# A change to a kernel

A Trainium2 kernel in raw Bass. Each change is traced through the code before it is run; then its result is given, and at the end why.

## The inputs

The reference program's inputs, by name, type and shape:

~~~text
x: float32 [8, 256, 512]
ctx_2048: float32 [8, 256, 512]
g_xattn: float32 [2]
g_ffn: float32 [2]
L0_xattn_w: float32 [512]
L0_xattn_u: float32 [512]
L0_ffn_W1: float32 [2048, 512]
L0_ffn_W2: float32 [512, 2048]
L0_ffn_W3: float32 [2048, 512]
L1_xattn_time_decay: float32 [512]
L1_xattn_time_first: float32 [512]
L1_ffn_gate_w: float32 [8, 512]
L1_ffn_w1: float32 [8, 1024, 512]
L1_ffn_w2: float32 [8, 512, 1024]
L1_ffn_w3: float32 [8, 1024, 512]
~~~

## The kernel

This version passes the check below. Parts that the changes do not touch are left out, as marked.

~~~python
# ... lines 1 to 3 stand in the diff
F32 = mybir.dt.float32
F16 = mybir.dt.float16
I32 = mybir.dt.int32
ALU = mybir.AluOpType
ACT = mybir.ActivationFunctionType
AX = mybir.AxisListType.X
P = 128
BATCH, T, D = 8, 256, 512
TOK = BATCH * T
NT = 512
NG = TOK // NT
NB = NT // T
C = D // P
W = C * NT
H = 2048
J = H // P
E, I = 8, 1024
IC = I // P
TILES = NT // P
EPS = 1e-5
# ... lines 24 to 29 stand in the diff
LIST = E * TOK + SPARE + P
EXPERT = 2 * C * I + IC * D
ADD, SUB, MUL, MAXO = ALU.add, ALU.subtract, ALU.mult, ALU.max
BRANCHES = [("pre", 0)]
for _g in range(NG):
    if _g + 1 < NG:
        BRANCHES.append(("pre", _g + 1))
    if _g >= 1:
# ... lines 38 to 53 stand in the diff
    with ctx:
        def sb(name, shape, dt):
            return ctx.enter_context(nc.sbuf_tensor(name, shape, dt))
        def sem(name):
            return ctx.enter_context(nc.semaphore(name))
        xn_rows = nc.dram_tensor("xn_rows", (TOK, D), F32).ap()
        x3_rows = nc.dram_tensor("x3_rows", (TOK, D), F32).ap()
        row_list = nc.dram_tensor("row_list", (LIST, 1), I32).ap()
        y_rows = nc.dram_tensor("y_rows", (SLOTS * P, D), F32).ap()
# ... lines 63 to 65 left out
        w1s = w16[:, 0:n1].rearrange("p (s c h) -> p s c h", s=2, c=C)
        w3s = w16[:, n1:2 * n1].rearrange("p (s c h) -> p s c h", s=2, c=C)
        w2s = w16[:, 2 * n1:2 * n1 + 2 * J * D].rearrange("p (s j d) -> p s j d", s=2, j=J)
        X = sb("X", [P, 3, C, NT], F32)
        V = sb("V", [P, W], F32)
        K = sb("K", [P, W], F32)
        E1 = sb("E1", [P, W], F32)
        E2 = sb("E2", [P, W], F32)
# ... lines 74 to 81 stand in the diff
        nm = sb("nm", [P, 2, C], F32)
        um = sb("um", [P, 2, C], F32)
        gn = sb("gn", [P, 4], F32)
# ... lines 85 to 90 stand in the diff
        tris = sb("tris", [P, P], F16)
        ones1 = sb("ones1", [P, P], F16)
# ... lines 93 to 116 left out
        starts = sb("starts", [P, E], I32)
        PS = ctx.enter_context(nc.psum_tensor("PS", [P, 8, NT], F32))
# ... lines 119 to 125 stand in the diff
            lg_done tr_done xt_done raw_done tvar_done tr0_done xn_done x3_out xn_out d_done ex_done
            asg_done rank_done pos_done scat_done cum_done count_done table_done
            idx_in rows_in xT_done xT_used up_done act_done slot_down aT_done aT_used y_out
# ... lines 129 to 135 stand in the diff
        ysto = [sem(f"y_store{n}") for n in range(2)]
        c_x3 = [sem(f"c_x3_{n}") for n in range(2)]
        c_y = [sem(f"c_y_{n}") for n in range(2)]
        c_st = [sem(f"c_st_{n}") for n in range(2)]
        xg = lambda g: X[:, g % 3, :, :].rearrange("p c n -> p (c n)")
        ch = lambda t, c: t[:, c * NT:(c + 1) * NT]
        seq = lambda t: t[:, :].rearrange("p (a t) -> p a t", t=T)
        later = lambda t: seq(t)[:, :, 1:T]
        before = lambda t: seq(t)[:, :, 0:T - 1]
# ... lines 145 to 170 stand in the diff
        posts_before = lambda b: sum(kind == "post" for kind, _ in BRANCHES[:b])
        grow = [SPs[:, n * D:(n + 1) * D] for n in range(2)]
        xTt = [SPs[:, (2 + n) * D:(3 + n) * D].rearrange("p (c n) -> p c n", c=C) for n in range(2)]
        sil = [K[:, 0:I], K[:, I:2 * I]]
        aTt = [SQs[:, n * I:(n + 1) * I].rearrange("p (c n) -> p c n", c=IC) for n in range(2)]
        yt = [V[:, n * D:(n + 1) * D] for n in range(2)]
        idxt = sb("idxt", [P, 2], I32)
        cx3 = [E1[:, n * D:(n + 1) * D] for n in range(2)]
        cy = [[E2[:, (2 * n + k) * D:(2 * n + k + 1) * D] for k in range(2)] for n in range(2)]
        @blockv.sync
        def _(sp):
            def load_v(b):
                if b >= 1:
                    sp.wait_ge(s["v_used"], b)
# ... lines 185 to 191 stand in the diff
            sp.dma_start(vec[:, :, :], vecs).then_inc(s["hot_in"], 16)
            sp.dma_start(gn[:, :], gains).then_inc(s["hot_in"], 16)
# ... lines 194 to 207 stand in the diff
            for b in range(1, len(BRANCHES)):
                load_v(b)
                kind, g = BRANCHES[b]
                if kind == "pre" and g + 1 < 3:
                    load_x(g + 1)
                if kind == "post":
                    sp.wait_ge(s["xt_done"], TILES * (g + 1))
                    sp.dma_start(x3_rows[g * NT:(g + 1) * NT, :].rearrange("(i p) d -> p i d", p=P), cn(E1[:, :])).then_inc(s["x3_out"], 16)
                    if g + 3 < NG:
                        load_x(g + 3)
                    sp.wait_ge(s["xn_done"], g + 1)
                    sp.dma_start(xn_rows[g * NT:(g + 1) * NT, :].rearrange("(i p) d -> p i d", p=P), cn(K[:, :])).then_inc(s["xn_out"], 16)
            sp.wait_ge(s["down_done"], NG * J)
            wreg = weights[:, :].rearrange("p (b n) -> p b n", b=2)
            sp.wait_ge(s["table_done"], 1)
            for e in range(E):
                if e >= 1:
                    sp.wait_ge(wl, 32 * e)
                if e >= 2:
                    first = sp.value_load(starts[0:1, e - 2:e - 1], min_val=1, max_val=SLOTS + 1)
                    sp.wait_ge(s["slot_down"], first)
                sp.dma_start(wreg[:, e % 2, 0:2 * C * I], e13[e, :, :]).then_inc(wl, 16)
                sp.dma_start(wreg[:, e % 2, 2 * C * I:EXPERT], e2[e, :, :]).then_inc(wl, 16)
            x3v = x3_rows.rearrange("(i p) d -> i p d", p=P)
            outv = out.rearrange("(i p) d -> i p d", p=P)
            def load_x3(i):
                if i >= 2:
                    sp.wait_ge(c_st[i % 2], 16 * (i // 2))
                sp.dma_start(cx3[i % 2], x3v[i, :, :]).then_inc(c_x3[i % 2], 16)
            sp.wait_ge(s["x3_out"], 16 * NG)
            load_x3(0)
            load_x3(1)
            for i in range(TOK // P):
                sp.wait_ge(s["c_out"], i + 1)
                sp.dma_start(outv[i, :, :], cx3[i % 2]).then_inc(c_st[i % 2], 16)
                if i + 2 < TOK // P:
                    load_x3(i + 2)
            for n in range(2):
                sp.wait_ge(c_st[n], 16 * (TOK // P // 2))
        @blockv.gpsimd
        def _(gp):
            chain = [0]
            def link(ins):
                chain[0] += 1
# ... lines 252 to 271 stand in the diff
                gp.wait_ge(s["e2_done"], b + 1)
                gp.tensor_tensor(K[:, :], E1[:, :], V[:, :], MUL).then_inc(s["ev1_done"], 1)
                gp.wait_ge(s["q_done"], b + 1)
                gp.wait_ge(s["ev1_done"], b + 1)
                gp.tensor_tensor(E1[:, :], E2[:, :], V[:, :], MUL).then_inc(s["ev2_done"], 1)
            def scatter(g):
                gp.wait_ge(s["list_zero"], 16)
                gp.wait_ge(s["pos_done"], g + 1)
                gp.wait_ge(s["const_in"], 16 * len(CONSTS))
                for i in range(g * TILES, (g + 1) * TILES):
# ... lines 282 to 301 stand in the diff
            gp.wait_ge(s["wkv_done"], len(BRANCHES))
            def first_row(i):
# ... lines 304 to 338 left out
        def _(act):
            chain = [0]
            def link(ins):
                chain[0] += 1
                ins.then_inc(s["achain"], 1)
                act.wait_ge(s["achain"], chain[0])
# ... lines 345 to 363 stand in the diff
                    ins = act.activation(w2s[:, 0, 4 * a + jj, :], bank(OUT0 + a), ACT.Copy, scale=float(H) ** -0.5)
                ins.then_inc(s["had_hi"], 1)
            def run(kind, g, step):
# ... lines 367 to 373 stand in the diff
                        act.wait_ge(s["wkv_done"], b + 1)
                    else:
                        if b >= 1:
                            act.wait_ge(s["wkv_done"], b)
                        if kind == "pre":
                            act.wait_ge(x_in[g % 3], 16 * (g // 3 + 1))
# ... lines 380 to 386 stand in the diff
                    act.activation(M_, bank(S0), ACT.Copy)
# ... lines 388 to 396 stand in the diff
                elif step == "exps":
                    n = norm_index(kind, g, 0)
                    act.wait_ge(s["k_done"], n + 1)
                    for c in range(C):
                        ins = act.activation(ch(E1, c), ch(K, c), ACT.Exp, bias=nm[:, layer, c:c + 1])
                    ins.then_inc(s["e1_done"], 1)
# ... lines 403 to 409 stand in the diff
                    act.activation(later(E2), later(E2), ACT.Exp, scale=-1.0).then_inc(s["rec_done"], 1)
                elif step == "rows":
                    for i in range(TILES):
                        act.wait_ge(s["tr_done"], TILES * g + i + 1)
                        act.activation(E1[:, i * D:(i + 1) * D], bank(S0 + i % 2), ACT.Copy).then_inc(s["xt_done"], 1)
                elif step == "gate":
                    act.wait_ge(s["tvar_done"], g + 1)
                    link(act.activation(rt[:, 0, :], mv[:, :, 1], ACT.Ln, bias=eps[:, 0:1]))
                    act.activation(rt[:, 0, :], rt[:, 0, :], ACT.Exp, scale=-0.5).then_inc(s["tr0_done"], 1)
                    act.wait_ge(s["d_done"], g + 1)
                    act.activation(q[4][:, :, :], q[4][:, :, :], ACT.Exp, scale=-1.0)
                    act.activation(q[5][:, :, :], q[5][:, :, :], ACT.Exp, scale=-1.0).then_inc(s["ex_done"], 1)
            def chunk(g, j):
                n = J * g + j
# ... lines 424 to 426 left out
                link(act.activation(sg[:, j % 2, :], bank(ABANK), ACT.Exp, scale=-1.0 / (SW * SX)))
                link(act.activation(sg[:, j % 2, :], sg[:, j % 2, :], ACT.Ln, bias=one[:, 0:1]))
                act.activation(sg[:, j % 2, :], sg[:, j % 2, :], ACT.Exp, scale=-1.0).then_inc(s["sig_done"], 1)
                if n >= 2:
# ... lines 431 to 462 stand in the diff
                act.wait_ge(s["act_done"], i + 1)
                act.activation(sil[0], h1, ACT.Exp, scale=-1.0).then_inc(s["sig_steps"], 1)
                act.wait_ge(s["sig_steps"], 2 * i + 1)
                act.activation(sil[0], sil[0], ACT.Ln, bias=one[:, 0:1]).then_inc(s["sig_steps"], 1)
                act.wait_ge(s["sig_steps"], 2 * i + 2)
                act.activation(sil[0], sil[0], ACT.Exp, scale=-1.0).then_inc(s["sil_done"], 1)
                act.wait_ge(s["xT_done"], i + 2)
                act.activation(xTt[1 - par], bank(4).rearrange("p (c n) -> p c n", c=C), ACT.Copy).then_inc(s["xT_used"], 1)
                act.wait_ge(s["aT_done"], i + 1)
                if not (isinstance(i, int) and i == 0):
                    act.wait_ge(s["slot_down"], i)
                act.activation(aTt[par], aTp, ACT.Copy).then_inc(s["aT_used"], 1)
            aTp = PS[:, 5:7, :].rearrange("p b n -> p (b n)").rearrange("p (c n) -> p c n", c=IC)
            act.wait_ge(s["xn_out"], 16 * NG)
            act.wait_ge(s["xT_done"], 1)
            act.activation(xTt[0], bank(4).rearrange("p (c n) -> p c n", c=C), ACT.Copy).then_inc(s["xT_used"], 1)
# ... lines 479 to 483 left out
        def _(ve):
            chain = [0]
            def link(ins):
                chain[0] += 1
                ins.then_inc(s["vchain"], 1)
# ... lines 489 to 501 stand in the diff
            def newton(r, tmp, var, scale):
                link(ve.tensor_tensor(tmp, r, r, MUL))
                link(ve.scalar_tensor_tensor(tmp, var, EPS, tmp, ADD, MUL))
                link(ve.tensor_scalar(tmp, tmp, -0.5 * scale, 1.5 * scale, MUL, ADD))
                link(ve.tensor_tensor(tmp, tmp, r, MUL))
            def run(kind, g, step):
# ... lines 508 to 541 stand in the diff
                            t = slice(a * T, (a + 1) * T)
                            ins = ve.tensor_tensor_scan(dst[:, t], dec[:, layer, c:c + 1].to_broadcast([P, T]), src[:, t], 0.0, MUL, ADD)
                        last(ins)
                    ve.wait_ge(s["e1_done"], b + 1)
# ... lines 546 to 563 stand in the diff
                elif step == "rows":
                    ve.wait_ge(s["lg_done"], g + 1)
                    ve.tensor_copy(q[0][:, :, :], bank(S1)[:, 0:TILES * E].rearrange("p (i e) -> p i e", e=E)).then_inc(s["raw_done"], 1)
                    for i in range(TILES):
                        ve.wait_ge(s["xt_done"], TILES * g + i + 1)
                        link(ve.bn_stats(st[:, i, :], E1[:, i * D:(i + 1) * D]))
# ... lines 570 to 572 left out
                elif step == "gate":
                    ve.wait_ge(s["tr0_done"], g + 1)
                    newton(rt[:, 0, :], rt[:, 1, :], mv[:, :, 1], 1.0)
                    for i in range(TILES):
                        ins = ve.tensor_scalar(K[:, i * D:(i + 1) * D], E1[:, i * D:(i + 1) * D], mv[:, i, 0:1], rt[:, 1, i:i + 1], SUB, MUL)
# ... lines 578 to 593 left out
                    link(ve.scalar_tensor_tensor(ml, oh1, -3e38, lg, MUL, ADD))
                    top(ml, mx2, oh2)
                    tt(d1, wide_e(mx1), lg, SUB)
                    tt(d2, wide_e(mx2), ml, SUB)
# ... lines 598 to 602 left out
                    ve.tensor_tensor(f, oh1, oh2, ADD).then_inc(s["d_done"], 1)
                    ve.wait_ge(s["d_done"], g + 1)
                    for i in range(TILES):
                        link(ve.tensor_copy(a16[:, 1, i, :], cum[:, :]))
                        tt(cum[:, :], cum[:, :], q[8][:, i, :], ADD)
                    ve.tensor_copy(a16[:, 0, :, :], f).then_inc(s["asg_done"], 1)
                    ve.wait_ge(s["ex_done"], g + 1)
                    for k, (d, keep) in enumerate(((d1, keep1), (d2, keep2))):
                        tt(d, d, keep, MUL)
                        link(ve.tensor_reduce(sm, d, AX, ADD))
                        link(ve.reciprocal(sm, sm))
                        link(ve.tensor_scalar(mult[:, k, g * TILES:(g + 1) * TILES], sm, sc[:, 3:4], None, MUL))
                elif step == "rank":
# ... lines 616 to 619 left out
                    link(ve.tensor_tensor(f, rk, wide_i(ebs[:, :]), ADD))
                    for k, oh in enumerate((oh1, oh2)):
                        link(ve.tensor_tensor(tmp, oh, f, MUL))
                        link(ve.tensor_reduce(r4[3][:, :], tmp, AX, ADD))
# ... lines 624 to 628 left out
            def chunk(g, j):
                n = J * g + j
                ve.wait_ge(s["sig_done"], n + 1)
                ve.tensor_tensor(sg[:, j % 2, :], bank(ABANK), sg[:, j % 2, :], MUL).then_inc(s["s_done"], 1)
                ve.wait_ge(s["b_done"], n + 1)
                ve.wait_ge(s["s_done"], n + 1)
                ve.scalar_tensor_tensor(hid[:, j % 2, :], sg[:, j % 2, :], SH / (SW * SX) ** 2, bank(BBANK), MUL, MUL).then_inc(s["hid_done"], 1)
                ve.wait_ge(s["hh_done"], n + 1)
                ve.tensor_tensor(hs[:, j % 2, 1, :], hid[:, j % 2, :], hs[:, j % 2, 0, :], SUB).then_inc(s["hl_done"], 1)
            def resid(g):
                ve.wait_ge(s["down_done"], J * (g + 1))
                for c in range(C):
# ... lines 641 to 648 stand in the diff
            ve.wait_ge(s["gsum_ready"], 1)
            link(ve.tensor_copy(gsum[:, :], bank(S0)[:, 0:E]))
            ve.tensor_tensor(gw[:, :, :], gw[:, :, :], gsum[:, :].rearrange("p (o e) -> p o e", o=1).to_broadcast([P, C, E]), SUB).then_inc(s["gw_ready"], 1)
            for jj in range(4):
                ve.wait_ge(s["had_hi"], jj + 1)
                for a in range(4):
                    ins = ve.scalar_tensor_tensor(w2s[:, 1, 4 * a + jj, :], bank(OUT0 + a), float(H) ** -0.5, w2s[:, 0, 4 * a + jj, :], MUL, SUB)
                ins.then_inc(s["had_lo"], 1)
            for g in range(NG):
                if g >= 1:
# ... lines 659 to 670 stand in the diff
            wide16 = cnt[:, 0, :].rearrange("p (e o) -> p e o", o=1).to_broadcast([P, E, 16])
            link(ve.tensor_tensor(cmp16[:, :, :], wide16, blk[:, :].rearrange("p (o j) -> p o j", o=1).to_broadcast([P, E, 16]), ALU.is_gt))
            link(ve.tensor_reduce(cnt[:, 1, :], cmp16[:, :, :], AX, ADD))
            link(ve.memset(cnt[:, 3, :], 1.0))
            link(ve.tensor_tensor_scan(cnt[:, 2, :], cnt[:, 3, :], cnt[:, 1, :], 0.0, MUL, ADD))
            link(ve.tensor_scalar(cnt[:, 4, :], cnt[:, 2, :], 1.0, None, ADD))
# ... lines 677 to 680 left out
            link(ve.tensor_reduce(sl[:, 0, :], sle[:, :, :], AX, ADD))
            link(ve.tensor_tensor(sle[:, :, :], sle[:, :, :], cum3, MUL))
            link(ve.tensor_reduce(sl[:, 1, :], sle[:, :, :], AX, MAXO))
            link(ve.tensor_tensor(sl[:, 2, :], sno[:, :], sl[:, 1, :], SUB))
            link(ve.tensor_scalar(sl[:, 2, :], sl[:, 2, :], float(P), None, MUL))
            link(ve.scalar_tensor_tensor(sl[:, 2, :], sl[:, 0, :], float(TOK), sl[:, 2, :], MUL, ADD))
# ... lines 687 to 689 left out
            link(ve.tensor_scalar(sl[:, 3, :], sl[:, 0, :], 1.0, 32.0, ADD, MUL))
            link(ve.tensor_copy(table[:, 3, :], sl[:, 3, :]))
            link(ve.tensor_scalar(sl[:, 1, :], sl[:, 0, :], 1.0, None, ALU.is_equal))
            for e in range(3, E, 2):
                link(ve.scalar_tensor_tensor(sl[:, 1, :], sl[:, 0, :], float(e), sl[:, 1, :], ALU.is_equal, ADD))
            link(ve.tensor_scalar(sl[:, 1, :], sl[:, 1, :], float(EXPERT), None, MUL))
            link(ve.memset(cnt[:, 5, 0:1], 0.0))
            link(ve.tensor_scalar(cnt[:, 5, 1:E], cnt[:, 1, 0:E - 1], float(P), -float(TOK), MUL, ADD))
# ... lines 698 to 703 left out
            link(ve.tensor_reduce(cmp16[:, :, :].rearrange("p e j -> p (e j)")[:, 0:n2], posf[:, :, :], AX, ADD))
# ... lines 705 to 708 left out
            def hidden(i):
# ... lines 710 to 712 left out
                if not (isinstance(i, int) and i == 0):
# ... lines 714 to 734 left out
            for i in range(TOK // P):
                ve.wait_ge(c_x3[i % 2], 16 * (i // 2 + 1))
                ve.wait_ge(c_y[i % 2], 32 * (i // 2 + 1))
                link(ve.scalar_tensor_tensor(cx3[i % 2], cy[i % 2][0], mult[:, 0, i:i + 1], cx3[i % 2], MUL, ADD))
                ve.scalar_tensor_tensor(cx3[i % 2], cy[i % 2][1], mult[:, 1, i:i + 1], cx3[i % 2], MUL, ADD).then_inc(s["c_out"], 1)
        @blockv.tensor
        def _(te):
            PAIRS = ((0, 0), (0, 1), (1, 0))
            def run(kind, g, step):
                b = branch_index(kind, g)
                second = step.endswith("2")
# ... lines 746 to 753 stand in the diff
                    te.wait_ge(s["wkv_done"], b + 1)
                    te.wait_ge(s["gw_ready"], 1)
                    xv = X[:, g % 3, :, :]
                    for i in range(TILES):
                        for c in range(C):
                            ins = te.matmul(bank(S1)[:, i * E:(i + 1) * E], xv[:, c, i * P:(i + 1) * P], gw[:, c, :], start=(c == 0), stop=(c == C - 1))
                    ins.then_inc(s["lg_done"], 1)
                    for i in range(TILES):
                        if i == 1:
                            te.wait_ge(s["raw_done"], g + 1)
                        if i >= 2:
                            te.wait_ge(s["xt_done"], TILES * g + i - 1)
                        for c in range(C):
                            ins = te.transpose(bank(S0 + i % 2)[:, c * P:(c + 1) * P], xv[:, c, i * P:(i + 1) * P], idn[:, :])
# ... lines 768 to 779 stand in the diff
                        te.wait_ge(s[free], J * g + j)
                    for n, (a, b) in enumerate(PAIRS):
                        for c in range(C):
                            ins = te.matmul(bank(bk), w[:, a, c, bass.ds(j * P, P)], xs[:, g % 2, b, c, :],
                                            start=(n == 0 and c == 0), stop=(n == 2 and c == C - 1))
                    ins.then_inc(s[sem_], 1)
            def down(g, j, par):
                te.wait_ge(s["hl_done"], J * g + j + 1)
                first, last = isinstance(j, int) and j == 0, isinstance(j, int) and j == J - 1
                if first and g >= 1:
                    te.wait_ge(s["resid_done"], g)
                for c in range(C):
                    for n, (a, b) in enumerate(PAIRS):
                        ins = te.matmul(bank(OUT0 + c), w2s[:, a, j, c * P:(c + 1) * P], hs[:, par, b, :],
# ... lines 794 to 797 left out
            run("pre", 0, "sums")
            run("pre", 0, "sums2")
            te.wait_ge(s["gsum_ready"], 1)
# ... lines 801 to 807 stand in the diff
                for a in range(4):
                    for n, (k, half) in enumerate((k, half) for k in range(4) for half in range(2)):
                        sign = bin(a & k).count("1") % 2
# ... lines 811 to 816 stand in the diff
                up(g, 0)
# ... lines 818 to 832 stand in the diff
            load = lambda row, i, top: te.value_load(table[0:1, row, bass.ds(i, 1)], min_val=0, max_val=top)
            def rows_t(i, n, par):
                te.wait_ge(row_s[par], 16 * n)
                if not (isinstance(i, int) and i == 0):
                    te.wait_ge(s["xT_used"], i)
                for c in range(C):
                    ins = te.transpose(bank(4)[:, c * P:(c + 1) * P], grow[par][:, c * P:(c + 1) * P], idn[:, :])
                    if isinstance(i, int) and i == 0 and c == 0:
                        ins.then_inc(s["slot_down"], 1)
                ins.then_inc(s["xT_done"], 1)
            def experts_up(i, par):
# ... lines 844 to 847 left out
                for c in range(C):
                    for n in range(2 * I // NT):
                        ins = te.matmul(bank(n), xTt[par][:, c, :], weights[:, bass.ds(off + (2 * c * I + n * NT), NT)],
                                        start=(c == 0), stop=(c == C - 1))
                ins.then_inc(s["up_done"], 1)
            def experts_down(i, par):
# ... lines 854 to 856 left out
                for c in range(IC):
                    ins = te.matmul(bank(7), aTt[par][:, c, :], weights[:, bass.ds(off + (2 * C * I + c * D), D)],
                                    start=(c == 0), stop=(c == IC - 1))
                ins.then_inc(s["slot_down"], 1)
            def hidden_t(i):
                te.wait_ge(s["act_done"], i + 2)
                if not (isinstance(i, int) and i == 0):
# ... lines 864 to 867 left out
            def block(i, n, par):
                experts_up(i, par)
                rows_t(i + 1, n, 1 - par)
                if not (isinstance(i, int) and i == 0):
# ... lines 872 to 879 left out
def kernel(**inputs):
    import numpy as np
# ... lines 882 to 894 left out
    wide = lambda v, dt: np.broadcast_to(np.asarray(v, dt), (P, len(v)))
# ... lines 896 to 926 left out
~~~

## The check

Each version is built for the chip and then run in the instruction-level simulator with its race detector on. The run must end, and the outputs must be finite and agree with the reference within bounds. A version can fail by a data race, a semaphore race, a deadlock, NaN or inf, wrong values, a read of memory that it has not written, or a refusal by the build. The simulator fills memory that was never written with NaN and refuses most reads of bytes that still belong to an earlier tile. The race detector takes semaphore waits and drains, with what follows from them, as order. Queue order serves between TensorE's matmuls and transposes, except in the row-tile case below; on another engine it does not order a compute instruction's write after an earlier compute instruction's read, whatever the distance. It also counts as data races, when nothing orders them, two engines on one PSUM bank and 32-partition quadrant, reads included; two matmuls from different row tiles of one tiling mode into one bank and quadrant; and two Pool instructions in which different Q7 cores both read or both write the same 16 partitions, the cores being counted from each operand's start partition. A wait on an engine's compute instruction covers its earlier compute instructions. Most reads of SBUF or PSUM bytes last written under another tensor's name are refused, padding included.

## Change 1, to the kernel above

~~~diff
--- before.py
+++ after.py
@@ -1,3 +1,4 @@
+import math
 from contextlib import ExitStack
 import concourse.bass as bass
 from concourse import mybir
@@ -24,6 +25,7 @@
 JITTER2 = 0.02
 SW = 256.0
 SX = 64.0
+LN_SX = math.log(SX)
 SH = 16.0
 SLOTS = 2 * TOK // P + E - 1
 SPARE = (SLOTS - 2 * TOK // P) * P
@@ -38,16 +40,21 @@
         BRANCHES.append(("post", _g - 1))
 BRANCHES.append(("post", NG - 1))
 NORMS = [(k, g, i) for k, g in BRANCHES for i in range(2 if k == "pre" else 1)]
-PRE_STEPS = ["sums", "var", "norm", "exps", "mix", "sums2", "var2", "norm2"]
-POST_STEPS = ["sums", "var", "norm", "exps", "mix", "rows", "gate", "rank"]
+BESIDE = [[("pre", 1, "sums")], [("pre", 1, "norm")], [("pre", 1, "exps"), ("post", -2, "rank")], [("pre", 1, "scan")],
+          [("pre", 1, "den")], [("pre", 1, "mix")], [("pre", 1, "sums2")], [("pre", 1, "norm2")],
+          [("pre", 1, "low"), ("post", -1, "sums")], [("post", -1, "norm")], [("post", -1, "exps")],
+          [("post", -1, "scan")], [("post", -1, "den")], [("post", -1, "mix")], [("post", -1, "rows")],
+          [("post", -1, "gate")]]
+PROLOGUE = ["sums", ("w", 0), "norm", ("q", 0), ("w", 1), "exps", ("q", 1), ("w", 2), "scan", ("w", 3), ("q", 2), "den",
+            ("w", 4), "mix", ("q", 3), ("w", 5), "sums2", ("w", 6), "norm2", ("w", 7), "low"]
+EPILOGUE = [("post", NG - 1, s) for s in ("sums", "norm", "exps")] + [("post", NG - 2, "rank")] + \
+           [("post", NG - 1, s) for s in ("scan", "den", "mix", "rows", "gate", "rank")]
 def branch_index(kind, g):
     return BRANCHES.index((kind, g))
 def norm_index(kind, g, i):
     return NORMS.index((kind, g, i))
 def steps_beside(g, j):
-    if j < 8:
-        return ("pre", g + 1, PRE_STEPS[j]) if g + 1 < NG else None
-    return ("post", g - 1, POST_STEPS[j - 8]) if g >= 1 else None
+    return [(kind, g + d, step) for kind, d, step in BESIDE[j] if 0 <= g + d < NG]
 def build(nc, x_cm, ctx_cm, vecs, gains, w1t, w3t, w2t, gate_t, e13, e2, had, ones_mean, ident,
           tri, ones16, tok_id, ebase, desc, blocks, slot_no, out):
     ctx = ExitStack()
@@ -74,8 +81,9 @@
         SPs = sb("SPs", [P, W], F32)
         SQs = sb("SQs", [P, W], F32)
         xs = sb("xs", [P, 2, 2, C, NT], F16)
-        sg = sb("sg", [P, 2, NT], F32)
-        hid = sb("hid", [P, 2, NT], F32)
+        work = sb("work", [P, 4 * NT], F32)
+        sg = work[:, 0:2 * NT].rearrange("p (a n) -> p a n", a=2)
+        hid = work[:, 2 * NT:4 * NT].rearrange("p (a n) -> p a n", a=2)
         hs = sb("hs", [P, 2, 2, NT], F16)
         vec = sb("vec", [P, 4, C], F32)
         dec = sb("dec", [P, 2, C], F32)
@@ -85,6 +93,7 @@
         sc = sb("sc", [P, 4], F32)
         eps = sb("eps", [P, 1], F32)
         one = sb("one", [P, 1], F32)
+        lnsx = sb("lnsx", [P, 1], F32)
         hads = sb("hads", [P, 2, P], F16)
         onesm = sb("onesm", [P, P], F32)
         idn = sb("idn", [P, P], F32)
@@ -119,7 +128,7 @@
         bank = lambda n: PS[:, n, :]
         ABANK, BBANK, OUT0, S0, S1 = 0, 1, 2, 6, 7
         names = """const_in hot_in gains_th scal_ready decay_a dec_ready gsum_ready gmean_ready gw_ready zeroed
-            stage_scaled stage_bfly stage_hi stage_lo had_out had_hi had_lo zero_set list_zero
+            w_in w_hi w_lo q_bf q_hi q_lo xsum_done had_out had_hi had_lo zero_set list_zero
             v_in v_used sq_done sums_done stat_done msq_done var_done r0_done k_done xh_done xs_ready
             e1_done e2_done ev1_done ev2_done q_done den_done rec_done wkv_done
             a_done b_done sig_done s_done hid_done hh_done hl_done down_done out_done resid_done
@@ -129,7 +138,7 @@
             y_ready gathers g1_done sil_done sig_steps vchain achain gchain c_out""".split()
         s = {n: sem(n) for n in names}
         x_in = [sem(f"x_in{n}") for n in range(3)]
-        st_in = [sem(f"st_in{n}") for n in range(2)]
+        q_in = [sem(f"q_in{n}") for n in range(2)]
         wl = sem("expert_in")
         idx_s = [sem(f"idx_in{n}") for n in range(2)]
         row_s = [sem(f"rows_in{n}") for n in range(2)]
@@ -145,26 +154,15 @@
         wide = lambda t: t.rearrange("p (o n) -> p o n", o=1).to_broadcast([P, C, NT])
         cn = lambda t: t.rearrange("p (c n) -> p c n", c=C)
         M_, MSQ, VAR, RS = (E1[:, n * NT:(n + 1) * NT] for n in range(4))
-        stage = [X[:, 1 + n, :, :].rearrange("p c n -> p (c n)") for n in range(2)]
-        UNITS = 2 * C + 4
+        wstage = work[:, :]
+        qstage = [X[:, 1 + n, :, :].rearrange("p c n -> p (c n)") for n in range(2)]
+        qtmp = xs[:, 1, :, :, :].rearrange("p a c n -> p (a c n)").bitcast(F32)
+        NW, NQ = 2 * C, 4
+        def w_dst(u, half):
+            return (w1s, w3s)[u // C][:, half, u % C, :]
+        def q_dst(u, half):
+            return w2s[:, half, 4 * u:4 * u + 4, :].rearrange("p j d -> p (j d)")
         blockv = ctx.enter_context(nc.Block())
-        def unit_src(u):
-            if u < C:
-                return w1t[:, u, :]
-            if u < 2 * C:
-                return w3t[:, u - C, :]
-            j = 4 * (u - 2 * C)
-            return w2t[:, j:j + 4, :].rearrange("p j d -> p (j d)")
-        def unit_dst(u, half):
-            if u < C:
-                return w1s[:, half, u, :]
-            if u < 2 * C:
-                return w3s[:, half, u - C, :]
-            j = 4 * (u - 2 * C)
-            return w2s[:, half, j:j + 4, :].rearrange("p j d -> p (j d)")
-        unit_slot = lambda u: u % 2 if u < 2 * C else 0
-        def unit_loads(u):
-            return sum(unit_slot(v) == unit_slot(u) for v in range(u + 1))
         CONSTS = [(hads[:, :, :], had), (idn[:, :], ident), (tris[:, :], tri), (ones1[:, :], ones16),
                   (tid[:, :], tok_id), (ebs[:, :], ebase), (dsc[:, :], desc), (blk[:, :], blocks),
                   (sno[:, :], slot_no), (gw[:, :, :], gate_t)]
@@ -185,7 +183,7 @@
                 sp.dma_start(V[:, :], ctx_cm[BRANCHES[b][1], :, :]).then_inc(s["v_in"], 16)
             def load_x(g):
                 if g in (1, 2):
-                    sp.wait_ge(s["stage_lo"], UNITS)
+                    sp.wait_ge(s["q_lo"], NQ)
                 if g >= 3:
                     sp.wait_ge(s["tr_done"], TILES * (g - 2))
                 sp.dma_start(xg(g), x_cm[g, :, :]).then_inc(x_in[g % 3], 16)
@@ -194,14 +192,24 @@
             sp.dma_start(onesm[:, :], ones_mean).then_inc(s["hot_in"], 16)
             load_x(0)
             load_v(0)
+            def load_w(u):
+                if u >= 1:
+                    sp.wait_ge(s["w_lo"], u)
+                sp.dma_start(wstage, (w1t, w3t)[u // C][:, u % C, :]).then_inc(s["w_in"], 16)
+            def load_q(u):
+                if u >= 2:
+                    sp.wait_ge(s["q_lo"], u - 1)
+                sp.dma_start(qstage[u % 2], w2t[:, 4 * u:4 * u + 4, :].rearrange("p j d -> p (j d)")).then_inc(q_in[u % 2], 16)
+            load_w(0)
+            load_q(0)
+            load_q(1)
             for t, a in CONSTS:
                 sp.dma_start(t, a).then_inc(s["const_in"], 16)
-            for u in range(UNITS):
-                if u >= 1 and unit_slot(u) == 0 and u > 2 * C:
-                    sp.wait_ge(s["stage_lo"], u)
-                elif u >= 2:
-                    sp.wait_ge(s["stage_lo"], u - 1)
-                sp.dma_start(stage[unit_slot(u)], unit_src(u)).then_inc(st_in[unit_slot(u)], 16)
+            for item in [x for x in PROLOGUE if isinstance(x, tuple)]:
+                if item[0] == "w" and item[1] + 1 < NW:
+                    load_w(item[1] + 1)
+                if item[0] == "q" and item[1] + 2 < NQ:
+                    load_q(item[1] + 2)
             sp.wait_ge(s["zero_set"], 1)
             sp.dma_start(row_list.rearrange("(p n) o -> p (n o)", p=P), zero[:, :]).then_inc(s["list_zero"], 16)
             load_x(1)
@@ -252,20 +260,29 @@
                 ins.then_inc(s["gchain"], 1)
                 gp.wait_ge(s["gchain"], chain[0])
             gp.memset(zero[:, :], 0).then_inc(s["zero_set"], 1)
-            def split(u):
-                a = stage[unit_slot(u)]
-                gp.wait_ge(s["stage_scaled"], u + 1)
-                if u >= 2 * C:
-                    if u == 2 * C:
-                        gp.wait_ge(s["stage_lo"], u)
-                    b4 = stage[1].rearrange("p (b a d) -> p b a d", b=2, a=2)
-                    a4 = a.rearrange("p (b a d) -> p b a d", b=2, a=2)
-                    link(gp.tensor_tensor(b4[:, :, 0, :], a4[:, :, 0, :], a4[:, :, 1, :], ADD))
-                    link(gp.tensor_tensor(b4[:, :, 1, :], a4[:, :, 0, :], a4[:, :, 1, :], SUB))
-                    link(gp.tensor_tensor(a[:, 0:2 * D], stage[1][:, 0:2 * D], stage[1][:, 2 * D:4 * D], ADD))
-                    gp.tensor_tensor(a[:, 2 * D:4 * D], stage[1][:, 0:2 * D], stage[1][:, 2 * D:4 * D], SUB).then_inc(s["stage_bfly"], 1)
-                gp.wait_ge(s["stage_hi"], u + 1)
-                gp.tensor_tensor(unit_dst(u, 1), a, unit_dst(u, 0), SUB).then_inc(s["stage_lo"], 1)
+            def butterflies(u):
+                a = qstage[u % 2]
+                gp.wait_ge(q_in[u % 2], 16 * (u // 2 + 1))
+                b4 = qtmp.rearrange("p (b a d) -> p b a d", b=2, a=2)
+                a4 = a.rearrange("p (b a d) -> p b a d", b=2, a=2)
+                link(gp.tensor_tensor(b4[:, :, 0, :], a4[:, :, 0, :], a4[:, :, 1, :], ADD))
+                link(gp.tensor_tensor(b4[:, :, 1, :], a4[:, :, 0, :], a4[:, :, 1, :], SUB))
+                link(gp.tensor_tensor(a[:, 0:2 * D], qtmp[:, 0:2 * D], qtmp[:, 2 * D:4 * D], ADD))
+                gp.tensor_tensor(a[:, 2 * D:4 * D], qtmp[:, 0:2 * D], qtmp[:, 2 * D:4 * D], SUB).then_inc(s["q_bf"], 1)
+                gp.wait_ge(s["q_bf"], u + 1)
+            def xsum(kind, g, second):
+                b, n = branch_index(kind, g), norm_index(kind, g, int(second))
+                if b + second:
+                    gp.wait_ge(s["wkv_done"], b + second)
+                if n >= 1:
+                    gp.wait_ge(s["xsum_done"], n)
+                if kind == "pre" and not second:
+                    gp.wait_ge(x_in[g % 3], 16 * (g // 3 + 1))
+                if kind == "post":
+                    gp.wait_ge(s["resid_done"], g + 1)
+                xv = xg(g)
+                link(gp.tensor_tensor(E2[:, 0:2 * NT], xv[:, 0:2 * NT], xv[:, 2 * NT:4 * NT], ADD))
+                gp.tensor_tensor(E2[:, 2 * NT:3 * NT], E2[:, 0:NT], E2[:, NT:2 * NT], ADD).then_inc(s["xsum_done"], 1)
             def products(b):
                 gp.wait_ge(s["v_in"], 16 * (b + 1))
                 gp.wait_ge(s["e1_done"], b + 1)
@@ -282,20 +299,26 @@
                     for k in range(2):
                         gp.indirect_dma_start(row_list, bass.IndirectOffsetOnAxis(ap=pos[:, k, i:i + 1], axis=0),
                                               tid[:, i:i + 1], None).then_inc(s["scat_done"], 16)
-            for u in range(4):
-                split(u)
-            products(0)
-            for u in range(4, UNITS):
-                split(u)
+            def run(kind, g, step):
+                if step in ("sums", "sums2"):
+                    xsum(kind, g, step == "sums2")
+                if step == "exps":
+                    products(branch_index(kind, g))
+                if step == "rank":
+                    scatter(g)
+            run("pre", 0, "sums")
+            butterflies(0)
+            butterflies(1)
+            run("pre", 0, "exps")
+            butterflies(2)
+            butterflies(3)
+            run("pre", 0, "sums2")
             for g in range(NG):
                 for j in range(J):
-                    step = steps_beside(g, j)
-                    if step and step[2] == "exps":
-                        products(branch_index(step[0], step[1]))
-                    if step and step[2] == "rank":
-                        scatter(step[1])
-            products(branch_index("post", NG - 1))
-            scatter(NG - 1)
+                    for step in steps_beside(g, j):
+                        run(*step)
+            for step in EPILOGUE:
+                run(*step)
             gp.wait_ge(s["table_done"], 1)
             gp.wait_ge(s["scat_done"], 16 * 2 * TOK // P)
             gp.wait_ge(s["xn_out"], 16 * NG)
@@ -345,19 +368,16 @@
             act.wait_ge(s["hot_in"], 48)
             act.activation(gn[:, :], gn[:, :], ACT.Tanh).then_inc(s["gains_th"], 1)
             act.preload_act_table_set("natural_log_exp_and_others")
-            act.wait_ge(s["zeroed"], 2)
+            act.wait_ge(s["zeroed"], 3)
             link(act.activation(vec[:, 2, :], vec[:, 2, :], ACT.Exp))
             act.activation(dec[:, 0, :], vec[:, 0, :], ACT.Exp)
             act.activation(dec[:, 1, :], vec[:, 2, :], ACT.Exp, scale=-1.0).then_inc(s["dec_ready"], 1)
-            def scale_unit(u):
-                sl_ = unit_slot(u)
-                act.wait_ge(st_in[sl_], 16 * unit_loads(u))
-                act.activation(stage[sl_], stage[sl_], ACT.Copy, scale=SW).then_inc(s["stage_scaled"], 1)
-            def high_unit(u):
-                act.wait_ge(s["stage_scaled"], u + 1)
-                if u >= 2 * C:
-                    act.wait_ge(s["stage_bfly"], u - 2 * C + 1)
-                act.activation(unit_dst(u, 0), stage[unit_slot(u)], ACT.Copy).then_inc(s["stage_hi"], 1)
+            def w_high(u):
+                act.wait_ge(s["w_in"], 16 * (u + 1))
+                act.activation(w_dst(u, 0), wstage, ACT.Copy, scale=SW).then_inc(s["w_hi"], 1)
+            def q_high(u):
+                act.wait_ge(s["q_bf"], u + 1)
+                act.activation(q_dst(u, 0), qstage[u % 2], ACT.Copy, scale=SW).then_inc(s["q_hi"], 1)
             def had_high(jj):
                 act.wait_ge(s["had_out"], jj + 1)
                 for a in range(4):
@@ -367,7 +387,7 @@
                 b = branch_index(kind, g)
                 layer = 0 if kind == "pre" else 1
                 second = step.endswith("2")
-                if step in ("sums", "sums2", "var", "var2", "norm", "norm2"):
+                if step in ("sums", "sums2", "norm", "norm2"):
                     n = norm_index(kind, g, int(second))
                 if step in ("sums", "sums2"):
                     if second:
@@ -380,7 +400,7 @@
                         else:
                             act.wait_ge(s["resid_done"], g + 1)
                     act.activation(SPs[:, :], xg(g), ACT.Square).then_inc(s["sq_done"], 1)
-                elif step in ("var", "var2"):
+                elif step in ("norm", "norm2"):
                     if posts_before(b):
                         act.wait_ge(s["x3_out"], 16 * posts_before(b))
                     act.wait_ge(s["stat_done"], n + 1)
@@ -388,9 +408,9 @@
                     act.activation(MSQ, bank(S0), ACT.Square).then_inc(s["msq_done"], 1)
                     act.wait_ge(s["var_done"], n + 1)
                     link(act.activation(RS, VAR, ACT.Ln, bias=eps[:, 0:1]))
-                    act.activation(RS, RS, ACT.Exp, scale=-0.5).then_inc(s["r0_done"], 1)
-                elif step == "norm2":
-                    act.wait_ge(s["k_done"], n + 1)
+                    act.activation(RS, RS, ACT.Exp, scale=-0.5, **({"bias": lnsx[:, 0:1]} if second else {})).then_inc(s["r0_done"], 1)
+                elif step == "low":
+                    act.wait_ge(s["k_done"], norm_index(kind, g, 1) + 1)
                     if g >= 2:
                         act.wait_ge(s["b_done"], J * (g - 1))
                     act.activation(xs[:, g % 2, 0, :, :].rearrange("p c n -> p (c n)"), K[:, :], ACT.Copy).then_inc(s["xh_done"], 1)
@@ -403,7 +423,7 @@
                     for c in range(C):
                         ins = act.activation(ch(E2, c), ch(K, c), ACT.Exp, bias=um[:, layer, c:c + 1])
                     ins.then_inc(s["e2_done"], 1)
-                elif step == "mix":
+                elif step == "den":
                     act.wait_ge(s["den_done"], b + 1)
                     act.wait_ge(s["ev2_done"], b + 1)
                     link(act.activation(later(E2), later(K), ACT.Ln))
@@ -431,32 +451,20 @@
                     act.wait_ge(s["down_done"], n - 1)
                 act.wait_ge(s["hid_done"], n + 1)
                 act.activation(hs[:, j % 2, 0, :], hid[:, j % 2, :], ACT.Copy).then_inc(s["hh_done"], 1)
-            for u in range(2):
-                scale_unit(u)
-                high_unit(u)
-            run("pre", 0, "sums")
-            run("pre", 0, "var")
-            for u in range(2, 4):
-                scale_unit(u)
-                high_unit(u)
-            run("pre", 0, "exps")
-            run("pre", 0, "mix")
-            run("pre", 0, "sums2")
-            run("pre", 0, "var2")
-            run("pre", 0, "norm2")
-            for u in range(4, UNITS):
-                scale_unit(u)
-                high_unit(u)
+            for item in PROLOGUE:
+                if isinstance(item, str):
+                    run("pre", 0, item)
+                else:
+                    (w_high if item[0] == "w" else q_high)(item[1])
             for jj in range(4):
                 had_high(jj)
             for g in range(NG):
                 for j in range(J):
                     chunk(g, j)
-                    step = steps_beside(g, j)
-                    if step:
+                    for step in steps_beside(g, j):
                         run(*step)
-            for step in POST_STEPS:
-                run("post", NG - 1, step)
+            for step in EPILOGUE:
+                run(*step)
             h1 = PS[:, 0:2, :].rearrange("p b n -> p (b n)")
             def block(i, par):
                 act.wait_ge(s["up_done"], i + 1)
@@ -489,13 +497,14 @@
                 ve.wait_ge(s["vchain"], chain[0])
             ve.memset(eps[:, :], EPS).then_inc(s["zeroed"], 1)
             ve.memset(one[:, :], 1.0).then_inc(s["zeroed"], 1)
+            ve.memset(lnsx[:, :], LN_SX).then_inc(s["zeroed"], 1)
             link(ve.memset(cum[:, :], 0.0))
             ve.wait_ge(s["hot_in"], 48)
             for lay in range(2):
                 link(ve.tensor_scalar(nm[:, lay, :], vec[:, 1 + 2 * lay, :], 0.0, -1.0, MAXO, MUL))
                 link(ve.tensor_tensor(um[:, lay, :], vec[:, 1 + 2 * lay, :], nm[:, lay, :], ADD))
             ve.wait_ge(s["gains_th"], 1)
-            link(ve.tensor_scalar(sc[:, 0:2], gn[:, 0:2], -1.0, None, MUL))
+            link(ve.tensor_copy(sc[:, 0:2], gn[:, 0:2]))
             link(ve.tensor_scalar(sc[:, 2:3], gn[:, 2:3], 1.0 / (SW * SH), None, MUL))
             link(ve.tensor_copy(sc[:, 3:4], gn[:, 3:4]))
             ve.wait_ge(s["dec_ready"], 1)
@@ -508,34 +517,28 @@
                 b = branch_index(kind, g)
                 layer = 0 if kind == "pre" else 1
                 second = step.endswith("2")
-                if step in ("sums", "sums2", "var", "var2", "norm", "norm2"):
+                if step in ("sums", "sums2", "norm", "norm2"):
                     n = norm_index(kind, g, int(second))
                 if step in ("sums", "sums2"):
-                    if kind == "pre" and not second:
-                        ve.wait_ge(x_in[g % 3], 16 * (g // 3 + 1))
-                    xv = xg(g)
-                    link(ve.tensor_tensor(E2[:, 0:2 * NT], xv[:, 0:2 * NT], xv[:, 2 * NT:4 * NT], ADD))
-                    link(ve.tensor_tensor(E2[:, 2 * NT:3 * NT], E2[:, 0:NT], E2[:, NT:2 * NT], ADD))
                     ve.wait_ge(s["sq_done"], n + 1)
                     link(ve.tensor_tensor(SPs[:, 0:2 * NT], SPs[:, 0:2 * NT], SPs[:, 2 * NT:4 * NT], ADD))
                     ve.tensor_tensor(E2[:, 3 * NT:4 * NT], SPs[:, 0:NT], SPs[:, NT:2 * NT], ADD).then_inc(s["sums_done"], 1)
-                elif step in ("var", "var2"):
+                elif step in ("norm", "norm2"):
                     ve.wait_ge(s["msq_done"], n + 1)
                     ve.tensor_tensor(VAR, bank(S1), MSQ, SUB).then_inc(s["var_done"], 1)
                     if posts_before(b):
                         ve.wait_ge(s["xn_out"], 16 * posts_before(b))
                     link(ve.tensor_tensor(cn(K[:, :]), cn(xg(g)), wide(M_), SUB))
-                elif step in ("norm", "norm2"):
+                    if kind == "pre" and not second:
+                        ve.wait_ge(x_in[g % 3], 16 * (g // 3 + 1))
                     ve.wait_ge(s["r0_done"], n + 1)
-                    ve.wait_ge(s["var_done"], n + 1)
-                    newton(RS, MSQ, VAR, SX if second else 1.0)
-                    ve.tensor_tensor(cn(K[:, :]), cn(K[:, :]), wide(MSQ), MUL).then_inc(s["k_done"], 1)
-                    if second:
-                        ve.wait_ge(s["xh_done"], g + 1)
-                        ve.wait_ge(s["k_done"], n + 1)
-                        f = lambda half: xs[:, g % 2, half, :, :].rearrange("p c n -> p (c n)")
-                        ve.tensor_tensor(f(1), K[:, :], f(0), SUB).then_inc(s["xs_ready"], 1)
-                elif step == "exps":
+                    ve.tensor_tensor(cn(K[:, :]), cn(K[:, :]), wide(RS), MUL).then_inc(s["k_done"], 1)
+                elif step == "low":
+                    ve.wait_ge(s["xh_done"], g + 1)
+                    ve.wait_ge(s["k_done"], norm_index(kind, g, 1) + 1)
+                    f = lambda half: xs[:, g % 2, half, :, :].rearrange("p c n -> p (c n)")
+                    ve.tensor_tensor(f(1), K[:, :], f(0), SUB).then_inc(s["xs_ready"], 1)
+                elif step == "scan":
                     def scan(dst, src, last):
                         for a in range(C * NB):
                             c = a // NB
@@ -546,18 +549,16 @@
                     scan(SQs, E1, lambda ins: ins.then_inc(s["q_done"], 1))
                     ve.wait_ge(s["ev1_done"], b + 1)
                     scan(SPs, K, link)
+                elif step == "den":
                     ve.wait_ge(s["e2_done"], b + 1)
                     ve.wait_ge(s["q_done"], b + 1)
                     ve.tensor_tensor(later(K), later(E2), before(SQs), ADD).then_inc(s["den_done"], 1)
-                elif step == "mix":
                     ve.wait_ge(s["ev2_done"], b + 1)
                     link(ve.tensor_tensor(later(E1), later(E1), before(SPs), ADD))
+                elif step == "mix":
                     ve.wait_ge(s["rec_done"], b + 1)
-                    ve.wait_ge(s["den_done"], b + 1)
-                    link(ve.tensor_tensor(later(K), later(K), later(E2), MUL))
-                    link(ve.scalar_tensor_tensor(later(K), later(K), -2.0, later(E2), ADD, MUL))
-                    link(ve.tensor_tensor(later(E1), later(E1), later(K), MUL))
-                    ve.tensor_scalar(seq(E1)[:, :, 0:1], seq(V)[:, :, 0:1], -1.0, None, MUL).then_inc(s["v_used"], 1)
+                    link(ve.tensor_tensor(later(E1), later(E1), later(E2), MUL))
+                    ve.tensor_copy(seq(E1)[:, :, 0:1], seq(V)[:, :, 0:1]).then_inc(s["v_used"], 1)
                     ve.wait_ge(s["v_used"], b + 1)
                     ve.scalar_tensor_tensor(xg(g), E1[:, :], sc[:, layer:layer + 1], xg(g), MUL, ADD).then_inc(s["wkv_done"], 1)
                     ve.wait_ge(s["wkv_done"], b + 1)
@@ -641,8 +642,15 @@
                     ins = ve.scalar_tensor_tensor(X[:, g % 3, c, :], bank(OUT0 + c), sc[:, 2:3], X[:, g % 3, c, :], MUL, ADD)
                 ins.then_inc(s["resid_done"], 1)
                 ve.wait_ge(s["resid_done"], g + 1)
-            for step in PRE_STEPS:
-                run("pre", 0, step)
+            for item in PROLOGUE:
+                if isinstance(item, str):
+                    run("pre", 0, item)
+                elif item[0] == "w":
+                    ve.wait_ge(s["w_hi"], item[1] + 1)
+                    ve.scalar_tensor_tensor(w_dst(item[1], 1), wstage, SW, w_dst(item[1], 0), MUL, SUB).then_inc(s["w_lo"], 1)
+                else:
+                    ve.wait_ge(s["q_hi"], item[1] + 1)
+                    ve.scalar_tensor_tensor(q_dst(item[1], 1), qstage[item[1] % 2], SW, q_dst(item[1], 0), MUL, SUB).then_inc(s["q_lo"], 1)
             ve.wait_ge(s["const_in"], 16 * len(CONSTS))
             ve.tensor_reduce(gsum[:, :], gw[:, :, :].rearrange("p c e -> p e c"), AX, ADD).then_inc(s["gsum_ready"], 1)
             ve.wait_ge(s["gmean_ready"], 1)
@@ -659,12 +667,11 @@
                     resid(g - 1)
                 for j in range(J):
                     chunk(g, j)
-                    step = steps_beside(g, j)
-                    if step:
+                    for step in steps_beside(g, j):
                         run(*step)
             resid(NG - 1)
-            for step in POST_STEPS:
-                run("post", NG - 1, step)
+            for step in EPILOGUE:
+                run(*step)
             ve.tensor_copy(a16[:, 0, 0, :], cum[:, :]).then_inc(s["cum_done"], 1)
             ve.wait_ge(s["count_done"], 1)
             link(ve.tensor_copy(cnt[:, 0, :], bank(S1)[:, 0:E]))
@@ -746,8 +753,10 @@
                 if step in ("sums", "sums2"):
                     n = norm_index(kind, g, int(second))
                     te.wait_ge(s["sums_done"], n + 1)
+                    te.wait_ge(s["xsum_done"], n + 1)
                     if n >= 1:
                         te.wait_ge(s["var_done"], n)
+                    norms_taken[0] = n + 1
                     te.matmul(bank(S0), onesm[:, :], E2[:, 2 * NT:3 * NT], start=True, stop=True)
                     te.matmul(bank(S1), onesm[:, :], E2[:, 3 * NT:4 * NT], start=True, stop=True).then_inc(s["stat_done"], 1)
                 elif step == "rows":
@@ -768,12 +777,14 @@
                         ins.then_inc(s["tr_done"], 1)
                 elif step == "rank":
                     te.wait_ge(s["asg_done"], g + 1)
+                    te.wait_ge(s["var_done"], norms_taken[0])
                     te.wait_ge(s["xt_done"], TILES * (g + 1))
                     for i in range(TILES):
                         o = bank(S0)[:, i * E:(i + 1) * E]
                         te.matmul(o, tris[:, :], a16[:, 0, i, :], start=True, stop=False)
                         ins = te.matmul(o, ones1[:, :], a16[:, 1, i, :], start=False, stop=True)
                     ins.then_inc(s["rank_done"], 1)
+            norms_taken = [0]
             def up(g, j):
                 for bk, w, sem_, free in ((ABANK, w1s, "a_done", "s_done"), (BBANK, w3s, "b_done", "hid_done")):
                     if not (isinstance(j, int) and J * g + j == 0):
@@ -801,7 +812,7 @@
             te.wait_ge(s["var_done"], 2)
             te.matmul(bank(S0)[:, 0:E], onesm[:, :], gsum[:, :], start=True, stop=True).then_inc(s["gmean_ready"], 1)
             te.wait_ge(s["const_in"], 16 * len(CONSTS))
-            te.wait_ge(s["stage_lo"], UNITS)
+            te.wait_ge(s["q_lo"], NQ)
             for jj in range(4):
                 if jj >= 1:
                     te.wait_ge(s["had_lo"], jj)
@@ -811,6 +822,7 @@
                         ins = te.matmul(bank(OUT0 + a), hads[:, sign, :], w2s[:, half, 4 * k + jj, :], start=(n == 0), stop=(n == 7))
                 ins.then_inc(s["had_out"], 1)
             te.wait_ge(s["had_lo"], 4)
+            te.wait_ge(s["w_lo"], NW)
             te.wait_ge(s["gw_ready"], 1)
             for g in range(NG):
                 te.wait_ge(s["xs_ready"], g + 1)
@@ -818,15 +830,13 @@
                 for j in range(1, J):
                     up(g, j)
                     down(g, j - 1, (j - 1) % 2)
-                    step = steps_beside(g, j - 1)
-                    if step:
+                    for step in steps_beside(g, j - 1):
                         run(*step)
                 down(g, J - 1, (J - 1) % 2)
-                step = steps_beside(g, J - 1)
-                if step:
+                for step in steps_beside(g, J - 1):
                     run(*step)
-            for step in POST_STEPS:
-                run("post", NG - 1, step)
+            for step in EPILOGUE:
+                run(*step)
             te.wait_ge(s["cum_done"], 1)
             te.matmul(bank(S1)[:, 0:E], ones1[:, :], a16[:, 0, 0, :], start=True, stop=True).then_inc(s["count_done"], 1)
             te.wait_ge(s["table_done"], 1)
~~~

### Trace

1. Hunks in diff order.
 - Constants: `import math`, `LN_SX`.
 - Schedules: `BESIDE`, `PROLOGUE`, `EPILOGUE`; `steps_beside` now returns a list.
 - Tensors: `work` holds `sg` and `hid`; `lnsx` is new.
 - Semaphores: `w_*`, `q_*`, `xsum_done`, `q_in` replace the stage ones.
 - Staging: `wstage` is all of `work`, `qstage` is X slots 1 and 2, `qtmp` is `xs[:, 1]` seen as F32.
 - SP: `load_w`, `load_q`, and `load_x(1)`/`load_x(2)` gated on `q_lo`.
 - Pool: `butterflies`, and `xsum`, which takes over from Vector the sum of X into `E2[:, 0:3*NT]`.
 - ACT: `w_high`, `q_high`, statistics inside `norm`, bias `lnsx`, new `low` and `den`.
 - Vector: Newton removed from norm and reciprocal, signs changed, low halves formed by Vector, steps split.
 - PE: waits on `xsum_done`, `q_lo`, `w_lo`; `norms_taken`; loops over lists.

2. Sizes and names. `work` is 4*512 F32, the sum of the old `sg` and `hid`. `xs[:, 1]` is 2*4*512 = 4096 F16, which is 2048 F32 = W, so `qtmp` fits. `lnsx` adds one F32 per partition. It is written by `ve.memset(lnsx...)`, and ACT waits `zeroed` 3 before its first use. This closes.

3. Can `sg` overwrite `wstage` while it is still read? PE waits `te.wait_ge(s["w_lo"], NW)`, 8, before the group loop. ACT's `sg` write reads ABANK, which PE fills only after that. Vector's last low write raises `w_lo` to 8. On reload, `load_w(u)` waits `w_lo` u, and Vector waits `w_hi`, so ACT's read is covered too. Closed.

4. `qtmp` and `qstage`. `butterflies(0)` links its first three operations, and its fourth raises `q_bf`, which Pool waits for before `butterflies(1)` writes `qtmp`. ACT waits `q_bf`, Vector waits `q_hi`, and `load_q(2)` waits `q_lo` 1. `load_x(1)` waits `q_lo` 4. `xs[:, 1]` is next written by ACT in `low` of pre 1; ACT has passed `q_bf` 4 in `q_high(3)`. Closed.

5. Values. The old mix formed -(reciprocal) through -2.0, with `sc` negated as well. The new mix multiplies by the positive reciprocal and copies `sc` unnegated, and the first column is copied positive. The sign agrees. RS = exp(-0.5 ln v + ln 64) = 64/sqrt(v), matching the old scale SX. The low half `wstage*SW - hi` matches the former split. No fault of sign or scale shows.

6. Does the prologue deadlock? SP: `load_w(0)`, `load_q(0)`, `load_q(1)`, then per item. ACT and Vector follow the same `PROLOGUE`. Pool runs sums, butterflies 0 and 1, products, butterflies 2 and 3, sums2. `butterflies(2)` needs `load_q(2)`, which needs `q_lo` 1 from item ("q", 0), early in Vector's list. Pool's products need `e1_done` and `e2_done`, which come after ("q", 1), itself needing `butterflies(1)`. No cycle appears.

7. `rank` is moved to the next group's j=2. PE waits `var_done` for `norms_taken[0]`, the norm whose statistics it has already issued; Vector ran that norm at j=1. Vector's read of S0 in rank precedes its own `sums_done` of sums2, which PE waits for before S0 is written again. Closed on the printed lines.

8. `xsum` and E2. Writers: `gp.tensor_tensor(E2[:, 0:2 * NT], ...)`, then `E2[:, 2 * NT:3 * NT]`. The reader is PE: `te.matmul(bank(S0), onesm[:, :], E2[:, 2 * NT:3 * NT], ...)`. PE waits `xsum_done` n+1, so read after write is ordered. Is Pool's next write ordered after that read? Pool's waits are `wkv_done` b+second, `xsum_done` n (Pool's own), and `x_in` or `resid_done`. None is `stat_done` or `var_done`, so each transitive path must be checked.

9. Within one branch, sums2 after sums: Pool waits `wkv_done` b+1. Vector's wkv came after its norm, which waited `msq_done`, which ACT raised after `stat_done` n+1. The read by PE for the first norm is covered. Closed.

10. Between branches, first trip: pre 0 sums2 (n=1), then pre 1 sums (n=2, b=1). Pool waits `wkv_done` 1, met by pre 0's mix, before sums2's statistics; `xsum_done` 2, its own; and `x_in[1]` 16. That load comes after SP's `load_w(7)`, which waits `w_lo` 7, and after `q_lo` 4. Vector raises `w_lo` 7 at ("w", 6), which lies between sums2 and norm2. It follows only `sums_done`, not `stat_done`. ACT's `w_hi` 7 likewise comes before norm2's `stat_done` wait. So nothing reaches Pool from PE's matmul of n=1. The load's long time makes a clash of values unlikely, but it supplies no order.

11. Middle trip, g=1. BRANCHES are pre0, pre1, pre2, post0, ..., so post0 has b=3 and n=6, and pre2's second norm has n=5. At j=6 Pool writes E2 for n=5 after `wkv_done` 3. At j=7 Pool has nothing to run. At j=8 it waits `wkv_done` 3 (met already), `xsum_done` 6 (its own preceding operation), and `resid_done` 1, raised by Vector's `resid(0)` before the chunks of g=1. All can be met at once, so Pool starts overwriting E2 while PE may still be waiting for `sums_done` 6 or for its turn behind the up and down matmuls of j=6. Pool's write of `E2[:, 2*NT:3*NT]` is unordered against PE's read, and real corruption is possible: the second norm's mean could be taken from post 0's sums.

12. Did the old code need such a wait? There Vector wrote this sum in its own stream, after the preceding norm had waited `msq_done` (hence `stat_done`). Moving the writer to Pool dropped that order. The Trainium skill's architecture page states that engines run in parallel and synchronise only through semaphores, so Pool's place in its schedule gives nothing.

13. Remaining: Vector's `E2[:, 3*NT:4*NT]` write stays behind its norm's `msq_done`, so that half is ordered. Final drains and the expert phase are unaffected by printed lines. Some middle lines are left out, but every line of `xsum` and Pool's loop between those runs is printed.

14. Weighing: one fault, the write of E2 by Pool in `xsum` against PE's statistics matmul of the previous norm. It is met first at pre 0 sums2 against pre 1 sums, and again at every later branch boundary of pre to post. The missing order holds on every schedule, so the race detector is forecast to report it before any value check.

Verdict before the run: it fails with a data race (chance of passing: 6 in 100).

### Result

The version failed with a data race.

~~~text
RaceCondition: Single-core race (core 0)
WRITE(E2) without proper synchronization with prior op READ(E2) which is PE instruction #3, but this WRITE is only synchronized with PE instructions through #2.
Prior Instruction I-3490 :  PE Matmult wait:S[var_done]>=1 out=[dt.float32@PS_set+3072:[[4096, 128], [1, 512]]] in=[dt.float32@E2_set+1024:[[2048, 128], [1, 512]], dt.float32@onesm_set:[[128, 128], [1, 128]]] start_tensor_calc=True stop_tensor_calc=True tile_size=(128, 128) tile_position=(0, 0) 
Current Instruction I-336 :  PL TensorTensor wait:S[gchain]>=15 out=[dt.float32@E2_set+1024:[[2048, 128], [1, 512]]] in=[dt.float32@E2_set:[[2048, 128], [1, 512]], dt.float32@E2_set+512:[[2048, 128], [1, 512]]] op=AluOpType.add  update:S[xsum_done]++1
~~~

## Trying a fix

Step 10 found it: `gchain` 15 places I-336 in `xsum` for pre 1 (n=2), and PE #3, I-3490, is the n=1 read into bank 6. Waiting for `stat_done` n before Pool overwrites E2 covers every norm boundary, step 11's included.

~~~diff
--- before.py
+++ after.py
@@ -277,4 +277,5 @@
                 if n >= 1:
                     gp.wait_ge(s["xsum_done"], n)
+                    gp.wait_ge(s["stat_done"], n)
                 if kind == "pre" and not second:
                     gp.wait_ge(x_in[g % 3], 16 * (g // 3 + 1))
~~~

`stat_done` rises on the matmul after the E2 read and covers that read, so the write is ordered for each n. PE reaches count n using only sums that Pool and Vector have already produced, so no cycle appears. The sum of X stays on Pool. What remains is another fault hidden behind the first race, or the bounds now that the norm has no Newton step; passing is likely. Chance of passing: 87 in 100.

The patched version passed the check.

The run confirms that the race is gone and no other fault shows; the patched version was not run on a chip. The patch cures the fault: Pool keeps the sum. The wait also holds its first add, into `E2[:, 0:2 * NT]`, which the statistics matmuls do not read. Pool's own `xsum_done` n wait is now implied. The forecast's "already produced" is false for Vector: `sums_done` n may still be pending, but it does not wait on Pool's new write.

## Why change 1 failed

The deciding rule is the check's: only waits, drains and what follows from them order two engines. In the original kernel Vector made this sum, after its preceding `var` step had waited `msq_done`, which ACT raises after `stat_done`; that path kept the read before the write. The Trainium skill's architecture page calls unsynchronised access a real hazard, so a chip could take a wrong mean; not run.

The trace in hindsight. The forecast of the trace was right, and by the true cause: step 8 asked for the missing path and step 10 named the very pair.

Step 6 is false in "which come after ("q", 1)": `PROLOGUE` puts "exps" before `("q", 1)`. Its no-cycle finding stands, as `butterflies(1)` precedes the products.

Step 7 is false for g = 3 in "Vector ran that norm at j=1": there the last norm is post 1's, run at j=9 of g = 2. No `sums2` follows that rank either: the next write of S0 is for post 2's `sums` at j=8, which also waits `sums_done`. The ranks of post 2 and post 3 stand in `EPILOGUE`, not at a j=2.

Step 14's list omits pre 1 to pre 2, also open: `wkv_done` 2 and `x_in[2]` follow no n = 3 matmul.

The result bears out step 10: the load supplies no order. The message did not reach the later boundaries in step 11; the patched version, which waits there too, passed.

To carry over. When a producer moves from one engine to another, list the readers of the previous contents of its buffer, and trace a path of waits or drains from each read to the new engine's next write; the old engine's unrelated waits may have been that path.
